# Per-half semaphores for the rounded weight chunks, and a named constant for half the chunk count

A Trainium2 kernel in raw Bass, reviewed for correctness before it was run.

## The reference

~~~python
import numpy as np
import jax
import jax.numpy as jnp
def _softmax(x, axis=-1):
    return jax.nn.softmax(x, axis=axis)
def _gelu(x):
    return jax.nn.gelu(x, approximate=True)
def _silu(x):
    return jax.nn.silu(x)
def _sigmoid(x):
    return jax.nn.sigmoid(x)
def _layernorm(x, axis=-1, eps=1e-05):
    m = jnp.mean(x, axis=axis, keepdims=True)
    v = jnp.var(x, axis=axis, keepdims=True)
    return (x - m) / jnp.sqrt(v + eps)
def _scatter_add(tgt, idx, src, axis=0):
    return tgt.at[idx].add(src)
def _segment_sum(src, seg, n):
    return jax.ops.segment_sum(src, seg, n)
kernel_name = 'mk_adaln_ffn_d1_seqx_r4_96a314'
def setup_inputs(seed: int=0):
    np.random.seed(seed)
    _w = jnp.asarray
    def _rec_inputs():
        import jax
        import jax.numpy as jnp
        _rk = jax.random.key(seed)
        x = -7.109e-05 + 0.9999 * jax.random.normal(jax.random.fold_in(_rk, 1), (32, 64, 512), jnp.float32)
        _lenS = 64 - jax.random.randint(jax.random.fold_in(_rk, 7), (32,), 0, max(1, 64 // 4) + 1, jnp.int32)
        _lenS2 = 64 - jax.random.randint(jax.random.fold_in(_rk, 8), (32,), 0, max(1, 64 // 4) + 1, jnp.int32)
        itok_B_1_198 = jax.random.randint(jax.random.fold_in(_rk, 11), (32,), 1, 199, jnp.int32)
        return (x, itok_B_1_198)
    x, itok_B_1_198 = _rec_inputs()
    def _L0_cond_setup():
        import jax, jax.numpy as jnp
        import numpy as np
        B, C, T = (128, 64, 512)
        S, D = (200, 64)
        key = jax.random.key(seed)
        k1, k2, k3 = jax.random.split(key, 3)
        x = jax.random.normal(k1, (B, C, T), dtype=jnp.float32)
        conditions = jax.random.randint(k2, (B,), 0, S, dtype=jnp.int64)
        weights = jax.random.normal(k3, (S, C, D), dtype=jnp.float32) / jnp.sqrt(jnp.float32(C))
        return {'x': x, 'conditions': conditions, 'weights': weights}
    _L0_cond_all = _L0_cond_setup()
    _L0_cond_in = {k: v for k, v in _L0_cond_all.items() if k in ('weights',)}
    del _L0_cond_all
    def _L0_ffn_setup():
        import jax, jax.numpy as jnp
        import numpy as np
        NUM_EXPERTS = 8
        TOP_K = 2
        key = jax.random.key(seed)
        ks = jax.random.split(key, 7)
        B, S, H, I, E = (4, 512, 512, 512, NUM_EXPERTS)
        sc = 0.02
        return {'hidden_states': jax.random.normal(ks[0], (B, S, H), dtype=jnp.float32), 'gate_w': jax.random.normal(ks[1], (E, H), dtype=jnp.float32) * sc, 'gate_b': jax.random.normal(ks[2], (E,), dtype=jnp.float32) * sc, 'w1': jax.random.normal(ks[3], (E, 2 * I, H), dtype=jnp.float32) * sc, 'b1': jax.random.normal(ks[4], (E, 2 * I), dtype=jnp.float32) * sc, 'w2': jax.random.normal(ks[5], (E, H, I), dtype=jnp.float32) * sc, 'b2': jax.random.normal(ks[6], (E, H), dtype=jnp.float32) * sc}
    _L0_ffn_all = _L0_ffn_setup()
    _L0_ffn_in = {k: v for k, v in _L0_ffn_all.items() if k in ('gate_w', 'gate_b', 'w1', 'b1', 'w2', 'b2')}
    del _L0_ffn_all
    return {'x': x, 'itok_B_1_198': itok_B_1_198, 'L0_cond_weights': _L0_cond_in['weights'], 'L0_ffn_gate_w': _L0_ffn_in['gate_w'], 'L0_ffn_gate_b': _L0_ffn_in['gate_b'], 'L0_ffn_w1': _L0_ffn_in['w1'], 'L0_ffn_b1': _L0_ffn_in['b1'], 'L0_ffn_w2': _L0_ffn_in['w2'], 'L0_ffn_b2': _L0_ffn_in['b2']}
def reference(x, itok_B_1_198, L0_cond_weights, L0_ffn_gate_w, L0_ffn_gate_b, L0_ffn_w1, L0_ffn_b1, L0_ffn_w2, L0_ffn_b2):
    import jax
    import jax.numpy as jnp
    def _L0_cond_ref(x, conditions, weights):
        import jax, jax.numpy as jnp
        import numpy as np
        B, C, T = (128, 64, 512)
        S, D = (200, 64)
        w = weights[conditions]
        return jnp.einsum('bct,bcd->bdt', x, w)
    def _L0_ffn_ref(hidden_states, gate_w, gate_b, w1, b1, w2, b2):
        import jax, jax.numpy as jnp
        import numpy as np
        NUM_EXPERTS = 8
        TOP_K = 2
        B, S, H = hidden_states.shape
        x = hidden_states.reshape(-1, H)
        logits = x @ gate_w.T + gate_b
        top_vals, top_idx = jax.lax.top_k(logits, TOP_K)
        routing = jax.nn.softmax(top_vals.astype(jnp.float32), axis=-1).astype(x.dtype)
        out = jnp.zeros_like(x)
        E = w1.shape[0]
        for e in range(E):
            h = x @ w1[e].T + b1[e]
            x_glu = h[:, 0::2]
            x_lin = h[:, 1::2]
            y = x_glu * jax.nn.sigmoid(1.702 * x_glu) * (x_lin + 1.0)
            ye = y @ w2[e].T + b2[e]
            we = jnp.sum(routing * (top_idx == e), axis=-1)
            out = out + ye * we[:, None]
        return out.reshape(B, S, H)
    x = x + _L0_ffn_ref(_L0_cond_ref(x, itok_B_1_198, L0_cond_weights), L0_ffn_gate_w, L0_ffn_gate_b, L0_ffn_w1, L0_ffn_b1, L0_ffn_w2, L0_ffn_b2)
    return x
_drawn_inputs = setup_inputs
def setup_inputs(seed=0):
    import zlib
    import numpy as np
    out = dict(_drawn_inputs(seed))
    spreads = {}
    factors = {'L0_ffn_gate_b': 3.649, 'L0_ffn_b1': 8.0, 'L0_ffn_b2': 3.97}
    for name, (base, spread) in spreads.items():
        noise = np.random.default_rng([zlib.crc32(name.encode()), seed]).standard_normal(out[name].shape)
        drawn = base * np.exp(spread * noise) if base else spread * noise
        out[name] = jnp.asarray(drawn.astype(out[name].dtype))
    for name, factor in factors.items():
        out[name] = (out[name] * factor).astype(out[name].dtype)
    return out
~~~

## The kernel before

This version passed the check below.

Parts that the change does not touch are left out, as marked.

~~~python
from contextlib import ExitStack
import concourse.bass as bass
from concourse import mybir
P = 128
ALU = mybir.AluOpType
ACT = mybir.ActivationFunctionType
F32 = mybir.dt.float32
F32R = mybir.dt.float32r
BF16 = mybir.dt.bfloat16
I32 = mybir.dt.int32
AX_X = mybir.AxisListType.X
RING = 2
B_RING = 3
CHUNKS = 6
FLOOR = -3.0e38
def adaln_moe_kernel(nc, x, cond, cond_w, gate_w, gate_b, ffn_w, ffn_b, cond_rows, x0_rows, out):
    TOKENS, H = x.shape
    B = cond.shape[0]
    C = TOKENS // B
    E = ffn_w.shape[0]
    K = H // P
    I = H
    NT = TOKENS // P
    SLOTS = (2 * TOKENS + E * (P - 1)) // P
    NS = SLOTS + 1
    NP = 2 * NT
    GLU, LIN, DOWN = 0, K * I, 2 * K * I
    WLEN = 2 * K * I + K * H
    BG, BL, BD = 0, I, 2 * I
    BLEN = 2 * I + H
    NX = 8
    TX = NT // NX
    NG = 4
    TG = NT // NG
    X0_RING = 3 * TG
    EARLY = 2
    RANK_AT = 4
    GROUP = 4
    NXT = 2 * GROUP
    PIECE = WLEN // CHUNKS
    A_LOADS = 16 * CHUNKS // 2
    B_LOADS = 16 * CHUNKS // 2 + 16
    E_BITS, S_BITS = (E - 1).bit_length(), SLOTS.bit_length()
    AT_A = E_BITS
    AT_B = AT_A + 1
    AT_LIVE = AT_B + 1
    AT_END = AT_LIVE + 1
    AT_FIRST = AT_END + 1
    AT_BEFORE = AT_FIRST + S_BITS
    DVE_START = 3
    assert B == 2 * NT and C == 64 and ffn_w.shape[2] == WLEN and ffn_b.shape[1] == BLEN
    with ExitStack() as ctx:
        def sb(name, shape, dt=F32):
            return ctx.enter_context(nc.sbuf_tensor(name, shape, dt))
        def psum(name, shape):
            return ctx.enter_context(nc.psum_tensor(name, shape, F32))
        def sem(name):
            return ctx.enter_context(nc.semaphore(name))
        ident = sb("ident", [P, P])
        before = sb("before", [P, P], BF16)
        ones = sb("ones", [P, P], BF16)
        row_id = sb("row_id", [P, P])
        slot_id = sb("slot_id", [P, NS])
        rev_id = sb("rev_id", [P, E])
        fill_id = sb("fill_id", [P, NT])
        earlier = sb("earlier", [P, E, E])
        pad_id = sb("pad_id", [P, 1])
        cond_sb = sb("cond_sb", [B, 1], I32)
        w_diag = sb("w_diag", [P, NT, P])
        gw = sb("gw", [P, K, E])
        gw_split = sb("gw_split", [P, K, 2, E], F32R)
        gb = sb("gb", [P, E])
        gated = sb("gated", [P, NT, 2, E])
        xg8 = sb("xg8", [P, NT, E])
        logits = sb("logits", [P, NT, E])
        rest = sb("rest", [P, NT, E])
        hit = sb("hit", [P, NT, E])
        key = sb("key", [P, NT, E])
        best = sb("best", [P, 2, NT])
        pick = sb("pick", [P, 2, NT])
        chosen = sb("chosen", [P, 2, NT, E])
        gap = sb("gap", [P, NT])
        egap = sb("egap", [P, NT])
        den = sb("den", [P, NT])
        den_a = sb("den_a", [P, NT])
        share = sb("share", [P, NP])
        share_hi = sb("share_hi", [P, NP], F32R)
        mask = sb("mask", [P, NT + 1, E], BF16)
        full = sb("full", [P, E, NT])
        tiles_of = sb("tiles_of", [P, E])
# ... lines 91 to 101 left out
        with ExitStack() as early:
            cond_mats = early.enter_context(nc.sbuf_tensor("cond_mats", [B, C * C], F32))
# ... lines 104 to 122 left out
        BI = sb("BI", [P, B_RING * BLEN])
        raw = sb("raw", [P, WLEN])
        with ExitStack() as early:
            early.enter_context(nc.sbuf_tensor("first_half", [P, 2 * WLEN], F32))
            x_sb = early.enter_context(nc.sbuf_tensor("x_sb", [P, NT, H], F32))
            with ExitStack() as first:
                gated_x = first.enter_context(nc.sbuf_tensor("gated_x", [2 * E, NT * P], F32))
            slot_values = early.enter_context(nc.sbuf_tensor("slot_values", [P, NP, 3, NS], F32R))
        W = sb("W", [P, RING * 2 * WLEN], F32R)
        x_hi = W[:, 0:NXT * H].rearrange("p (n h) -> p n h", h=H)
        x_lo = W[:, NXT * H:2 * NXT * H].rearrange("p (n h) -> p n h", h=H)
        with ExitStack() as early:
            x0_sb = early.enter_context(nc.sbuf_tensor("x0_sb", [P, X0_RING, H], F32))
# ... lines 136 to 155 left out
        ps_rank = psum("ps_rank", [P, (NT + 1) * E])
        ps_log = psum("ps_log", [P, NT * E])
        ps_x0 = [ps_glu, ps_lin]
        ps_turn = [ps_xT, ps_yT, ps_z]
        ps_gated = [ps_glu, ps_lin]
        ps_tab = ps_gate
        NPS = len(ps_turn)
        s_cond = sem("s_cond")
        s_gate = sem("s_gate")
        s_x = [sem(f"s_x_part{n}") for n in range(NX)]
        s_wz = sem("s_wz")
        s_wg = sem("s_wg")
        s_wr = sem("s_wr")
        s_wd = sem("s_wd")
        s_const = sem("s_const")
        s_gws = sem("s_gws")
        s_turn = sem("s_turn")
        s_hi = sem("s_hi")
        s_lo = sem("s_lo")
        s_gx = sem("s_gx")
        s_gated = sem("s_gated")
        s_back = sem("s_back")
        s_xg8 = sem("s_xg8")
        s_x0 = sem("s_x0")
        s_x0c = sem("s_x0c")
        s_log = sem("s_log")
        s_rows = [sem(f"s_rows{n}") for n in range(NG)]
        s_pad = sem("s_pad")
        s_init = sem("s_init")
        s_gap = sem("s_gap")
        s_egap = sem("s_egap")
        s_mask = sem("s_mask")
        s_rank = sem("s_rank")
        s_slot_hot = sem("s_slot_hot")
        s_row_hot = sem("s_row_hot")
        s_hot = sem("s_hot")
        s_hot2 = sem("s_hot2")
        s_tab = sem("s_tab")
        s_route = sem("s_route")
        s_meta = sem("s_meta")
        s_dve = sem("s_dve")
        s_pool = sem("s_pool")
        loaded_a = sem("loaded_a")
        loaded_b = sem("loaded_b")
        gathered = sem("gathered")
        xT_made = sem("xT_made")
        xT_rounded = sem("xT_rounded")
        xT_ready = sem("xT_ready")
        split_hi = sem("split_hi")
        split_dve = sem("split_dve")
        split_pool = sem("split_pool")
        glu_made = sem("glu_made")
        lin_made = sem("lin_made")
        g_ready = sem("g_ready")
        sig_ready = sem("sig_ready")
        part_ready = sem("part_ready")
        y_ready = sem("y_ready")
        yT_made = sem("yT_made")
        yT_rounded = sem("yT_rounded")
        yT_ready = sem("yT_ready")
        z_made = sem("z_made")
        zb_ready = sem("zb_ready")
        zw_ready = sem("zw_ready")
        scattered = sem("scattered")
        s_last = sem("s_last")
        at_ready = sem("at_ready")
        turns = sem("turns")
        x_t = x.rearrange("(n p) h -> p n h", p=P)
        x0_t = x0_rows[0:TOKENS, :].rearrange("(n p) h -> p n h", p=P)
        out_t = out[0:TOKENS, :].rearrange("(n p) h -> p n h", p=P)
        w_parts = ffn_w.rearrange("e p (c n) -> e p c n", c=CHUNKS)
        raw_parts = raw[:].rearrange("p (c n) -> p c n", c=CHUNKS)
        pairs = cond_rows.rearrange("(n two) (c d) -> two c n d", two=2, d=C)
        N_CONST = 12
        INITS = 16 * (NG + 1)
        def word_of(eng, s):
            return eng.value_load(meta[0:1, bass.ds(s, 1)], min_val=0, max_val=(E << AT_BEFORE) - 1)
        def as_word(eng, register):
            return eng.snap(register, min_val=0, max_val=(E << AT_BEFORE) - 1)
        def bits(eng, word, at, n):
            return eng.snap((word >> at) & ((1 << n) - 1), min_val=0, max_val=(1 << n) - 1)
        def expert(eng, word):
            return bits(eng, word, 0, E_BITS)
        def expert_before(eng, word):
            return bits(eng, word, AT_BEFORE, E_BITS)
        def place_of_w(eng, e):
            return eng.snap((e & (RING - 1)) * (2 * WLEN), min_val=0, max_val=(RING - 1) * 2 * WLEN)
        def next_place_of_w(eng, e):
            return eng.snap(((e + 1) & (RING - 1)) * (2 * WLEN), min_val=0, max_val=(RING - 1) * 2 * WLEN)
        def place_of_b(eng, e):
            return eng.snap((e % B_RING) * BLEN, min_val=0, max_val=(B_RING - 1) * BLEN)
        def spread_values(eng, c):
            h = slice(c * NT, (c + 1) * NT)
            nas = [P, NT, 3, NS]
            return eng.tensor_tensor(slot_values[:, h, :, :], slot_hot[:, h, :].unsqueeze(2).to_broadcast(nas),
                                     values[:, h, :].unsqueeze(3).to_broadcast(nas), ALU.mult)
        block = ctx.enter_context(nc.Block())
        @block.sync
        def _(sp):
            sp.dma_start(cond_sb[:], cond).then_inc(s_cond, 16)
            def load_x(n):
                sp.dma_start(x_sb[:, n * TX:(n + 1) * TX, :], x_t[:, n * TX:(n + 1) * TX, :]).then_inc(s_x[n], 16)
            for n in range(NX // 2 + 1):
                load_x(n)
            sp.wait_ge(s_wg, 16)
            sp.dma_start(cond_rows, cond_mats[:]).then_inc(s_wr, 16)
            for n in range(NX // 2 + 1, NX):
                load_x(n)
            sp.wait_ge(s_wr, 16)
            sp.wait_ge(s_wz, 1)
            for half in range(2):
                rows = slice(half * C, (half + 1) * C)
                sp.dma_start(w_diag[rows, :, rows], pairs[half]).then_inc(s_wd, 16)
            def load(e, c):
                half, n, of = [(loaded_a, c, A_LOADS), (loaded_b, c - CHUNKS // 2, B_LOADS)][c >= CHUNKS // 2]
                sp.wait_ge(half, e * of + n * 16)
                sp.dma_start(raw_parts[:, c, :], w_parts[e, :, c, :]).then_inc(half, 16)
            def load_biases(e):
                at = (e % B_RING) * BLEN
                sp.wait_ge(loaded_b, e * B_LOADS + B_LOADS - 16)
                sp.dma_start(BI[:, at:at + BLEN], ffn_b[e].partition_broadcast(P)).then_inc(loaded_b, 16)
            for c in range(CHUNKS):
                sp.dma_start(raw_parts[:, c, :], w_parts[0, :, c, :]).then_inc([loaded_a, loaded_b][c >= CHUNKS // 2], 16)
            sp.dma_start(BI[:, 0:BLEN], ffn_b[0].partition_broadcast(P)).then_inc(loaded_b, 16)
            for n in range(NX):
                sp.wait_ge(s_x[n], 16)
            def start_out(n):
                sp.dma_start(out_t[:, n * TG:(n + 1) * TG, :], x_sb[:, n * TG:(n + 1) * TG, :]).then_inc(s_init, 16)
            for n in range(NG - 1):
                start_out(n)
            sp.wait_ge(split_pool, 2)
            sp.wait_ge(s_rows[NG - 1], 16)
            load(1, 0)
            load(1, 1)
            sp.wait_ge(gathered, 16)
            start_out(NG - 1)
            sp.dma_start(out[TOKENS:TOKENS + P, :], x_sb[:, 0, :]).then_inc(s_init, 16)
            for e in range(1, E):
                for c in range(CHUNKS):
                    if e == 1:
                        if c < 2:
                            continue
                    elif c < 4:
                        sp.wait_ge(split_dve, DVE_START + 4 * (e - 2) + c + 1)
                    else:
                        sp.wait_ge(split_pool, 2 * (e - 1) + c - 3)
                    load(e, c)
                load_biases(e)
            sp.wait_ge(loaded_a, A_LOADS * E)
            sp.wait_ge(loaded_b, B_LOADS * E)
            sp.wait_ge(s_init, INITS)
        @block.gpsimd
        def _(pool):
            nc.gpsimd.memset(ident[:], 0.0).then_inc(s_pool, 1)
            nc.gpsimd.memset(ones[:], 1.0).then_inc(s_pool, 1)
            nc.gpsimd.memset(earlier[:], 1.0).then_inc(s_pool, 1)
            pool.wait_ge(s_pool, 3)
            nc.gpsimd.affine_select(out=ident[:], in_=ident[:], compare_op=ALU.not_equal, fill=1.0, base=0,
                                    pattern=[[-1, P]], channel_multiplier=1).then_inc(s_const, 1)
            pool.wait_ge(s_cond, 16)
            nc.gpsimd.indirect_dma_start(
                out=cond_mats[:], out_offset=None, in_=cond_w.rearrange("s c d -> s (c d)"),
                in_offset=bass.IndirectOffsetOnAxis(ap=cond_sb[:, 0:1], axis=0)).then_inc(s_wg, 16)
            nc.gpsimd.memset(w_diag[:], 0.0).then_inc(s_wz, 1)
            nc.gpsimd.affine_select(out=before[:], in_=ones[:], compare_op=ALU.is_gt, fill=0.0, base=0,
                                    pattern=[[1, P]], channel_multiplier=-1).then_inc(s_const, 1)
            nc.gpsimd.affine_select(out=earlier[:], in_=earlier[:], compare_op=ALU.is_gt, fill=0.0, base=0,
                                    pattern=[[1, E], [-1, E]], channel_multiplier=0).then_inc(s_const, 1)
            def iota(t, pattern, base=0, mult=0):
                nc.gpsimd.iota(t, pattern=pattern, base=base, channel_multiplier=mult,
                               allow_small_or_imprecise_dtypes=True).then_inc(s_const, 1)
            iota(row_id[:], [[1, P]])
            iota(values[:, :, 0], [[0, 2], [P, NT]], base=1, mult=1)
            iota(slot_id[:], [[1, NS]])
            iota(rev_id[:], [[-1, E]], base=E)
            iota(fill_id[:], [[P, NT]])
            iota(pad_id[:], [[0, 1]], base=TOKENS + 1, mult=1)
            def low_first(c):
                at = c * PIECE
                pool.wait_ge(split_hi, c + 1)
                return nc.gpsimd.tensor_tensor(W[:, WLEN + at:WLEN + at + PIECE], raw[:, at:at + PIECE],
                                               W[:, at:at + PIECE].bitcast(F32), ALU.subtract)
            for c in range(CHUNKS):
                last = low_first(c)
            last.then_inc(split_pool, 2)
            pool.wait_ge(s_slot_hot, 1)
            spread_values(nc.gpsimd, 1).then_inc(s_hot2, 1)
            pool.wait_ge(s_route, 1)
            for n in range(NG):
                pool.wait_ge(s_rows[n], 16)
            pool.wait_ge(s_pad, 16)
            def gather(s):
                nc.gpsimd.tensor_copy(gather_at[:], tokens[:, bass.ds(s, 1)]).then_inc(at_ready, 1)
            def scatter(s):
                nc.gpsimd.tensor_copy(scatter_at[:], tokens[:, bass.ds(s, 1)]).then_inc(at_ready, 1)
            def start_gather():
                nc.gpsimd.indirect_dma_start(
                    out=xg[:], out_offset=None, in_=x0_rows[:, :],
                    in_offset=bass.IndirectOffsetOnAxis(ap=gather_at[:, 0:1], axis=0)).then_inc(gathered, 16)
            def start_scatter(done):
                nc.gpsimd.indirect_dma_start(
                    out=out[:, :], out_offset=bass.IndirectOffsetOnAxis(ap=scatter_at[:, 0:1], axis=0),
                    in_=zw[:], in_offset=None, compute_op=ALU.add).then_inc(done, 16)
            def split_down(word):
                with pool.If(bits(pool, word, AT_B, 1)):
                    e = expert(pool, word)
                    to = next_place_of_w(pool, e)
                    for c in (4, 5):
                        pool.wait_ge(split_hi, e * CHUNKS + (CHUNKS + c + 1))
                        nc.gpsimd.tensor_tensor(W[:, bass.ds(to + (WLEN + c * PIECE), PIECE)], raw[:, c * PIECE:(c + 1) * PIECE],
                                                W[:, bass.ds(to + c * PIECE, PIECE)].bitcast(F32),
                                                ALU.subtract).then_inc(split_pool, 1)
            for s in range(3):
                if s > 0:
                    pool.wait_ge(xT_made, s)
                gather(s)
                pool.wait_ge(at_ready, s + 1)
                start_gather()
            pool.wait_ge(s_meta, 1)
            split_down(word_of(pool, 0))
            pool.wait_ge(s_init, INITS)
            next_word = pool.alloc_register("next_word")
            word_back_1 = pool.alloc_register("word_back_1")
            word_back_2 = pool.alloc_register("word_back_2")
            pool.reg_load(next_word, meta[0:1, 3:4])
            pool.reg_load(word_back_1, meta[0:1, 2:3])
            pool.reg_load(word_back_2, meta[0:1, 1:2])
            with pool.Fori(3, NS) as s:
                word, word_2 = as_word(pool, next_word), as_word(pool, word_back_2)
                pool.reg_mov(word_back_2, word_back_1)
                pool.reg_mov(word_back_1, next_word)
                with pool.If(bits(pool, word, AT_LIVE, 1)):
                    pool.wait_ge(xT_made, s)
                    gather(s)
                    pool.wait_ge(at_ready, s * 2 - 2)
                    pool.sem_inc(turns, 1)
                    start_gather()
                    pool.wait_ge(zw_ready, s - 2)
                    scatter(s - 3)
                    pool.wait_ge(at_ready, s * 2 - 1)
                    pool.sem_inc(turns, 1)
                    start_scatter(scattered)
                    pool.reg_load(next_word, meta[0:1, bass.ds(s + 1, 1)])
                    split_down(word_2)
                    pool.wait_ge(scattered, s * 16 - 32)
                with pool.If(bits(pool, word, AT_END, 1)):
                    pool.wait_ge(xT_made, s)
                    gather(s)
                    pool.wait_ge(at_ready, s * 2 - 2)
                    pool.sem_inc(turns, 1)
                    start_gather()
                    pool.reg_mov(next_word, 0)
                    split_down(word_2)
                    for back in (3, 2, 1):
                        pool.wait_ge(zw_ready, s + (1 - back))
                        scatter(s - back)
                        pool.wait_ge(at_ready, s * 2 + (2 - back))
                        pool.sem_inc(turns, 1)
                        start_scatter([scattered, s_last][back == 1])
                        if back > 1:
                            pool.wait_ge(scattered, s * 16 + 16 * (1 - back))
            pool.wait_ge(s_last, 16)
        @block.scalar
        def _(act):
            act.dma_start(gw[:], gate_w).then_inc(s_gate, 16)
            act.dma_start(gb[:], gate_b.partition_broadcast(P)).then_inc(s_gate, 16)
            def copy_gated(g):
                act.wait_ge(s_gx, g + 1)
                nc.scalar.copy(gated_x[:, g * GROUP * P:(g + 1) * GROUP * P], ps_gated[g % 2][0:2 * E, :]).then_inc(s_gated, 1)
            for i in range(NT):
                act.wait_ge(s_turn, i + 1)
                if i >= NXT:
                    act.wait_ge(s_gx, (i - NXT) // GROUP + 1)
                nc.scalar.copy(x_hi[:, i % NXT, :], ps_turn[i % NPS][:]).then_inc(s_hi, 1)
                if i >= 2 * GROUP - 1 and i % GROUP == GROUP - 1:
                    copy_gated(i // GROUP - 1)
            copy_gated(NT // GROUP - 1)
            def exp_gap():
                act.wait_ge(s_gap, 1)
                nc.scalar.activation(egap[:], gap[:], ACT.Exp).then_inc(s_egap, 1)
                nc.scalar.activation(den_a[:], gap[:], ACT.Sigmoid)
            def round_first(c):
                act.wait_ge([loaded_a, loaded_b][c >= CHUNKS // 2], [A_LOADS, B_LOADS][c >= CHUNKS // 2])
                nc.scalar.copy(W[:, c * PIECE:(c + 1) * PIECE], raw[:, c * PIECE:(c + 1) * PIECE]).then_inc(split_hi, 1)
            for i in range(NT):
                if i == EARLY:
                    for c in range(CHUNKS // 2):
                        round_first(c)
                    act.dma_start(x0_rows[TOKENS:TOKENS + P, :], x_sb[:, 0, :]).then_inc(s_pad, 16)
                if i == RANK_AT:
                    exp_gap()
                act.wait_ge(s_x0, i + 1)
                if i >= X0_RING and i % TG == 0:
                    act.wait_ge(s_rows[(i - X0_RING) // TG], 16)
                nc.scalar.copy(x0_sb[:, i % X0_RING, :], ps_x0[i % 2][:]).then_inc(s_x0c, 1)
                if EARLY <= i < EARLY + CHUNKS // 2:
                    round_first(i - EARLY + CHUNKS // 2)
                if i % TG == TG - 1:
                    n, at = i // TG, (i // TG) * TG % X0_RING
                    act.wait_ge(s_x0c, i + 1)
                    act.dma_start(x0_t[:, n * TG:(n + 1) * TG, :], x0_sb[:, at:at + TG, :]).then_inc(s_rows[n], 16)
            def copy_xT(s_plus_1):
                act.wait_ge(xT_made, s_plus_1)
                nc.scalar.copy(xT_hi[:], ps_xT[:]).then_inc(xT_rounded, 1)
            def sigmoid(s_plus_1):
                act.wait_ge(g_ready, s_plus_1)
                nc.scalar.activation(sig[:], g[:], ACT.Sigmoid, scale=1.702).then_inc(sig_ready, 1)
            def copy_yT(s_plus_1):
                act.wait_ge(yT_made, s_plus_1)
                nc.scalar.copy(yT_hi[:], ps_yT[:]).then_inc(yT_rounded, 1)
            def round_chunks(s, word, flag, chunks):
                with act.If(bits(act, word, flag, 1)):
                    e = expert(act, word)
                    to = next_place_of_w(act, e)
                    if 0 in chunks:
                        act.wait_ge(loaded_a, e * A_LOADS + 2 * A_LOADS)
                        if s is not zero:
                            act.wait_ge(lin_made, s)
                    if 3 in chunks:
                        act.wait_ge(loaded_b, e * B_LOADS + 2 * B_LOADS)
                    act.wait_ge(s_init, INITS)
                    for c in chunks:
                        if c == 4 and s is not zero:
                            act.wait_ge(z_made, bits(act, word, AT_FIRST, S_BITS))
                        nc.scalar.copy(W[:, bass.ds(to + c * PIECE, PIECE)], raw[:, c * PIECE:(c + 1) * PIECE]).then_inc(split_hi, 1)
            def round_early(s, word):
                round_chunks(s, word, AT_A, (0,))
                round_chunks(s, word, AT_B, (3,))
            def round_late(s, word):
                round_chunks(s, word, AT_A, (1, 2))
                round_chunks(s, word, AT_B, (4, 5))
            def weigh(s, s_plus_1):
                act.wait_ge(zb_ready, s_plus_1)
                nc.scalar.mul(zw[:], zb[:], share_of[:, bass.ds(s, 1)]).then_inc(zw_ready, 1)
            act.wait_ge(s_route, 1)
            zero, one = 0, 1
            copy_xT(1)
            sigmoid(1)
            act.wait_ge(lin_made, 1)
            copy_xT(2)
            act.wait_ge(s_meta, 1)
            word = word_of(act, zero)
            round_chunks(zero, word, AT_A, (0, 1, 2))
            round_chunks(zero, word, AT_B, (3, 4, 5))
            word = word_of(act, one)
            copy_yT(1)
            sigmoid(2)
            round_early(one, word)
            act.wait_ge(lin_made, 2)
            copy_xT(3)
            round_late(one, word)
            weigh(0, 1)
            next_word = act.alloc_register("next_word")
            act.reg_load(next_word, meta[0:1, 2:3])
            with act.Fori(2, NS) as s:
                word = as_word(act, next_word)
                with act.If(bits(act, word, AT_LIVE, 1)):
                    act.wait_ge(z_made, s - 1)
                    copy_yT(s)
                    sigmoid(s + 1)
                    act.reg_load(next_word, meta[0:1, bass.ds(s + 1, 1)])
                    round_early(s, word)
                    act.wait_ge(lin_made, s + 1)
                    copy_xT(s + 2)
                    round_late(s, word)
                    act.wait_ge(scattered, s * 16 - 16)
                    weigh(s - 1, s)
                with act.If(bits(act, word, AT_END, 1)):
                    act.wait_ge(z_made, s - 1)
                    copy_yT(s)
                    act.reg_mov(next_word, 0)
                    act.wait_ge(scattered, s * 16 - 16)
                    weigh(s - 1, s)
        @block.tensor
        def _(pe):
# ... lines 531 to 581 left out
            def tabulate(c):
# ... lines 583 to 588 left out
                return last
            for i in range(EARLY, NT):
                if i == RANK_AT:
                    ranks()
# ... lines 593 to 605 left out
            def product(dst, hi, lo, w_at, at, done):
                for k in range(K):
                    part = slice(k * P, (k + 1) * P)
                    w_hi = W[:, bass.ds(w_at + (at + k * I), I)]
                    w_lo = W[:, bass.ds(w_at + (WLEN + at + k * I), I)]
                    nc.tensor.matmul(dst[:], hi[:, part], w_hi, start=(k == 0), stop=False)
                    nc.tensor.matmul(dst[:], hi[:, part], w_lo, start=False, stop=False)
# ... lines 613 to 642 left out
            with pe.Fori(2, NS) as s:
                word = as_word(pe, next_word)
                with pe.If(bits(pe, word, AT_LIVE, 1)):
# ... lines 646 to 654 left out
                    turn_x(s * 16 + 32)
                    pe.reg_load(next_word, meta[0:1, bass.ds(s + 1, 1)])
                    down_ready(before_e)
                    pe.wait_ge(yT_ready, s)
# ... lines 659 to 670 left out
        def _(dve):
# ... lines 672 to 763 left out
            link(v.tensor_tensor(packed[:], packed[:], at_end[:], ALU.add))
            link(v.scalar_tensor_tensor(out=packed[:], in0=first_of[:], scalar=float(1 << AT_FIRST), in1=packed[:],
                                        op0=ALU.mult, op1=ALU.add))
            link(v.scalar_tensor_tensor(out=packed[:, 1:], in0=expert_of[:, 0:NS - 1], scalar=float(1 << AT_BEFORE),
                                        in1=packed[:, 1:], op0=ALU.mult, op1=ALU.add))
            link(v.tensor_scalar(lasts[:], ends[:], -1.0, None, ALU.add))
            link(v.tensor_scalar(turn_a[:], ends[:], -2.0, None, ALU.add))
            link(v.tensor_tensor(turn_a[:], turn_a[:], base[0:1, :], ALU.max))
            link(v.tensor_scalar(turn_b[:], base[0:1, :], 1.0, None, ALU.add))
            link(v.tensor_tensor(turn_a[:], turn_a[:], turn_b[:], ALU.min))
            link(v.tensor_scalar(turn_b[:], base[0:1, :], 2.0, None, ALU.add))
            link(v.tensor_tensor(turn_b[:], turn_b[:], lasts[:], ALU.min))
            esf = [1, NS, E - 1]
            for half, turn_of, at in ((0, turn_a, AT_A), (1, turn_b, AT_B)):
                link(v.tensor_tensor(at_turn[:], slot_id[0:1, :].unsqueeze(2).to_broadcast(esf),
                                     turn_of[:, 0:E - 1].unsqueeze(1).to_broadcast(esf), ALU.is_equal))
                link(v.tensor_reduce(splits[:, half, :], at_turn[:], AX_X, ALU.max))
                link(v.scalar_tensor_tensor(out=[packed[:], meta[:, 0:NS]][half], in0=splits[:, half, :], scalar=float(1 << at),
                                            in1=packed[:], op0=ALU.mult, op1=ALU.add))
            v.memset(turn_a[:], 0.0).then_inc(s_meta, 1)
            v.memset(turn_b[:], 0.0).then_inc(split_dve, DVE_START)
            def glu(b_at, s_plus_1):
                dve.wait_ge(glu_made, s_plus_1)
                v.tensor_tensor(g[:], ps_glu[:], BI[:, bass.ds(b_at + BG, I)], ALU.add).then_inc(g_ready, 1)
            def linear(b_at, s_plus_1):
                dve.wait_ge(lin_made, s_plus_1)
                v.tensor_tensor(lin[:], ps_lin[:], BI[:, bass.ds(b_at + BL, I)], ALU.add).then_inc(part_ready, 1)
            def gate_g(s_plus_1):
                dve.wait_ge(sig_ready, s_plus_1)
                v.tensor_tensor(gs[:], g[:], sig[:], ALU.mult).then_inc(part_ready, 1)
            def join(parts):
                dve.wait_ge(part_ready, parts)
                v.scalar_tensor_tensor(out=y[:], in0=lin[:], scalar=1.0, in1=gs[:],
                                       op0=ALU.add, op1=ALU.mult).then_inc(y_ready, 1)
            def low_xT(s_plus_1):
                dve.wait_ge(xT_rounded, s_plus_1)
                v.tensor_tensor(xT_lo[:], ps_xT[:], xT_hi[:].bitcast(F32), ALU.subtract).then_inc(xT_ready, 1)
            def low_yT(s_plus_1):
                dve.wait_ge(yT_rounded, s_plus_1)
                v.tensor_tensor(yT_lo[:], ps_yT[:], yT_hi[:].bitcast(F32), ALU.subtract).then_inc(yT_ready, 1)
            def down(b_at, s_plus_1):
                dve.wait_ge(z_made, s_plus_1)
                v.tensor_tensor(zb[:], ps_z[:], BI[:, bass.ds(b_at + BD, H)], ALU.add).then_inc(zb_ready, 1)
            def low_chunks(word, flag, chunks):
                with dve.If(bits(dve, word, flag, 1)):
                    e = expert(dve, word)
                    to = next_place_of_w(dve, e)
                    for c in chunks:
                        dve.wait_ge(split_hi, e * CHUNKS + (CHUNKS + c + 1))
                        v.tensor_tensor(W[:, bass.ds(to + (WLEN + c * PIECE), PIECE)], raw[:, c * PIECE:(c + 1) * PIECE],
                                        W[:, bass.ds(to + c * PIECE, PIECE)].bitcast(F32), ALU.subtract).then_inc(split_dve, 1)
            low_xT(1)
            dve.wait_ge(s_meta, 1)
            word = word_of(dve, 0)
            b_at = 0
            glu(b_at, 1)
            linear(b_at, 1)
            low_xT(2)
            gate_g(1)
            join(2)
            low_chunks(word, AT_A, (0, 1))
            low_chunks(word, AT_B, (2, 3))
            word = word_of(dve, 1)
            b_at, last_at = place_of_b(dve, expert(dve, word)), 0
            glu(b_at, 2)
            low_yT(1)
            linear(b_at, 2)
            low_xT(3)
            gate_g(2)
            join(4)
            down(last_at, 1)
            low_chunks(word, AT_A, (0, 1))
            low_chunks(word, AT_B, (2, 3))
            next_word = dve.alloc_register("next_word")
            dve.reg_load(next_word, meta[0:1, 2:3])
            with dve.Fori(2, NS) as s:
                word = as_word(dve, next_word)
                with dve.If(bits(dve, word, AT_LIVE, 1)):
                    b_at = place_of_b(dve, expert(dve, word))
                    last_at = place_of_b(dve, expert_before(dve, word))
                    glu(b_at, s + 1)
                    low_yT(s)
                    linear(b_at, s + 1)
                    low_xT(s + 2)
                    gate_g(s + 1)
                    dve.reg_load(next_word, meta[0:1, bass.ds(s + 1, 1)])
                    join(s * 2 + 2)
                    dve.wait_ge(zw_ready, s - 1)
                    down(last_at, s)
                    low_chunks(word, AT_A, (0, 1))
                    low_chunks(word, AT_B, (2, 3))
                with dve.If(bits(dve, word, AT_END, 1)):
                    last_at = place_of_b(dve, expert_before(dve, word))
                    low_yT(s)
                    dve.reg_mov(next_word, 0)
                    dve.wait_ge(zw_ready, s - 1)
                    down(last_at, s)
def kernel(x, itok_B_1_198, L0_cond_weights, L0_ffn_gate_w, L0_ffn_gate_b, L0_ffn_w1, L0_ffn_b1, L0_ffn_w2, L0_ffn_b2):
# ... lines 862 to 864 left out
    B, C, H = x.shape
    E = L0_ffn_w1.shape[0]
    K = H // P
# ... lines 868 to 882 left out
    ins = [nc.dram_tensor(n, a.shape, mybir.dt.from_np(a.dtype), kind="ExternalInput").ap() for n, a in arrays.items()]
    cond_rows = nc.dram_tensor("cond_rows", (B, C * C), F32, kind="Internal").ap()
    x0_rows = nc.dram_tensor("x0_rows", (B * C + P, H), F32, kind="Internal").ap()
    out = nc.dram_tensor("out", (B * C + P, H), F32, kind="ExternalOutput").ap()
# ... lines 887 to 890 left out
~~~

## The change

Each expert's weights arrive in six chunks. ScalarE rounds each chunk to float32r, then VectorE or GpSimd subtracts to form the low part. The change replaces the one rounding counter with one counter per half, so that chunks 0 to 2 and chunks 3 to 5 are counted separately, as their loads already are. A wait then depends only on the order of rounding within its own half, whichever way the two halves interleave. `HALF` replaces the repeated `CHUNKS // 2`.

~~~diff
--- before.py
+++ after.py
@@ -36,11 +36,12 @@
     EARLY = 2
     RANK_AT = 4
     GROUP = 4
     NXT = 2 * GROUP
+    HALF = CHUNKS // 2
     PIECE = WLEN // CHUNKS
-    A_LOADS = 16 * CHUNKS // 2
-    B_LOADS = 16 * CHUNKS // 2 + 16
+    A_LOADS = 16 * HALF
+    B_LOADS = 16 * HALF + 16
     E_BITS, S_BITS = (E - 1).bit_length(), SLOTS.bit_length()
     AT_A = E_BITS
     AT_B = AT_A + 1
     AT_LIVE = AT_B + 1
@@ -200,9 +201,9 @@
         gathered = sem("gathered")
         xT_made = sem("xT_made")
         xT_rounded = sem("xT_rounded")
         xT_ready = sem("xT_ready")
-        split_hi = sem("split_hi")
+        split_hi = [sem("split_hi_a"), sem("split_hi_b")]
         split_dve = sem("split_dve")
         split_pool = sem("split_pool")
         glu_made = sem("glu_made")
         lin_made = sem("lin_made")
@@ -266,17 +267,17 @@
             for half in range(2):
                 rows = slice(half * C, (half + 1) * C)
                 sp.dma_start(w_diag[rows, :, rows], pairs[half]).then_inc(s_wd, 16)
             def load(e, c):
-                half, n, of = [(loaded_a, c, A_LOADS), (loaded_b, c - CHUNKS // 2, B_LOADS)][c >= CHUNKS // 2]
+                half, n, of = [(loaded_a, c, A_LOADS), (loaded_b, c - HALF, B_LOADS)][c // HALF]
                 sp.wait_ge(half, e * of + n * 16)
                 sp.dma_start(raw_parts[:, c, :], w_parts[e, :, c, :]).then_inc(half, 16)
             def load_biases(e):
                 at = (e % B_RING) * BLEN
                 sp.wait_ge(loaded_b, e * B_LOADS + B_LOADS - 16)
                 sp.dma_start(BI[:, at:at + BLEN], ffn_b[e].partition_broadcast(P)).then_inc(loaded_b, 16)
             for c in range(CHUNKS):
-                sp.dma_start(raw_parts[:, c, :], w_parts[0, :, c, :]).then_inc([loaded_a, loaded_b][c >= CHUNKS // 2], 16)
+                sp.dma_start(raw_parts[:, c, :], w_parts[0, :, c, :]).then_inc([loaded_a, loaded_b][c // HALF], 16)
             sp.dma_start(BI[:, 0:BLEN], ffn_b[0].partition_broadcast(P)).then_inc(loaded_b, 16)
             for n in range(NX):
                 sp.wait_ge(s_x[n], 16)
             def start_out(n):
@@ -331,9 +332,9 @@
             iota(fill_id[:], [[P, NT]])
             iota(pad_id[:], [[0, 1]], base=TOKENS + 1, mult=1)
             def low_first(c):
                 at = c * PIECE
-                pool.wait_ge(split_hi, c + 1)
+                pool.wait_ge(split_hi[c // HALF], c % HALF + 1)
                 return nc.gpsimd.tensor_tensor(W[:, WLEN + at:WLEN + at + PIECE], raw[:, at:at + PIECE],
                                                W[:, at:at + PIECE].bitcast(F32), ALU.subtract)
             for c in range(CHUNKS):
                 last = low_first(c)
@@ -360,9 +361,9 @@
                 with pool.If(bits(pool, word, AT_B, 1)):
                     e = expert(pool, word)
                     to = next_place_of_w(pool, e)
                     for c in (4, 5):
-                        pool.wait_ge(split_hi, e * CHUNKS + (CHUNKS + c + 1))
+                        pool.wait_ge(split_hi[c // HALF], e * HALF + (HALF + c % HALF + 1))
                         nc.gpsimd.tensor_tensor(W[:, bass.ds(to + (WLEN + c * PIECE), PIECE)], raw[:, c * PIECE:(c + 1) * PIECE],
                                                 W[:, bass.ds(to + c * PIECE, PIECE)].bitcast(F32),
                                                 ALU.subtract).then_inc(split_pool, 1)
             for s in range(3):
@@ -434,23 +435,23 @@
                 act.wait_ge(s_gap, 1)
                 nc.scalar.activation(egap[:], gap[:], ACT.Exp).then_inc(s_egap, 1)
                 nc.scalar.activation(den_a[:], gap[:], ACT.Sigmoid)
             def round_first(c):
-                act.wait_ge([loaded_a, loaded_b][c >= CHUNKS // 2], [A_LOADS, B_LOADS][c >= CHUNKS // 2])
-                nc.scalar.copy(W[:, c * PIECE:(c + 1) * PIECE], raw[:, c * PIECE:(c + 1) * PIECE]).then_inc(split_hi, 1)
+                act.wait_ge([loaded_a, loaded_b][c // HALF], [A_LOADS, B_LOADS][c // HALF])
+                nc.scalar.copy(W[:, c * PIECE:(c + 1) * PIECE], raw[:, c * PIECE:(c + 1) * PIECE]).then_inc(split_hi[c // HALF], 1)
             for i in range(NT):
                 if i == EARLY:
-                    for c in range(CHUNKS // 2):
+                    for c in range(HALF):
                         round_first(c)
                     act.dma_start(x0_rows[TOKENS:TOKENS + P, :], x_sb[:, 0, :]).then_inc(s_pad, 16)
                 if i == RANK_AT:
                     exp_gap()
                 act.wait_ge(s_x0, i + 1)
                 if i >= X0_RING and i % TG == 0:
                     act.wait_ge(s_rows[(i - X0_RING) // TG], 16)
                 nc.scalar.copy(x0_sb[:, i % X0_RING, :], ps_x0[i % 2][:]).then_inc(s_x0c, 1)
-                if EARLY <= i < EARLY + CHUNKS // 2:
-                    round_first(i - EARLY + CHUNKS // 2)
+                if EARLY <= i < EARLY + HALF:
+                    round_first(i - EARLY + HALF)
                 if i % TG == TG - 1:
                     n, at = i // TG, (i // TG) * TG % X0_RING
                     act.wait_ge(s_x0c, i + 1)
                     act.dma_start(x0_t[:, n * TG:(n + 1) * TG, :], x0_sb[:, at:at + TG, :]).then_inc(s_rows[n], 16)
@@ -476,9 +477,9 @@
                     act.wait_ge(s_init, INITS)
                     for c in chunks:
                         if c == 4 and s is not zero:
                             act.wait_ge(z_made, bits(act, word, AT_FIRST, S_BITS))
-                        nc.scalar.copy(W[:, bass.ds(to + c * PIECE, PIECE)], raw[:, c * PIECE:(c + 1) * PIECE]).then_inc(split_hi, 1)
+                        nc.scalar.copy(W[:, bass.ds(to + c * PIECE, PIECE)], raw[:, c * PIECE:(c + 1) * PIECE]).then_inc(split_hi[c // HALF], 1)
             def round_early(s, word):
                 round_chunks(s, word, AT_A, (0,))
                 round_chunks(s, word, AT_B, (3,))
             def round_late(s, word):
@@ -808,9 +809,9 @@
                 with dve.If(bits(dve, word, flag, 1)):
                     e = expert(dve, word)
                     to = next_place_of_w(dve, e)
                     for c in chunks:
-                        dve.wait_ge(split_hi, e * CHUNKS + (CHUNKS + c + 1))
+                        dve.wait_ge(split_hi[c // HALF], e * HALF + (HALF + c % HALF + 1))
                         v.tensor_tensor(W[:, bass.ds(to + (WLEN + c * PIECE), PIECE)], raw[:, c * PIECE:(c + 1) * PIECE],
                                         W[:, bass.ds(to + c * PIECE, PIECE)].bitcast(F32), ALU.subtract).then_inc(split_dve, 1)
             low_xT(1)
             dve.wait_ge(s_meta, 1)
~~~

## The check

The check is the build for the chip, then a run in the instruction-level simulator with its race detector on. The run must end, and the outputs must be finite and agree with the reference within bounds. The ways it can end:

A. it passes
B. a data race: two accesses to the same memory (SBUF, PSUM or DRAM) that nothing orders, a PSUM bank conflict among them
C. a semaphore race: a wait that different increments can meet, or an increment or clear that is not ordered with a wait and can change what the wait sees
D. deadlock or hang: instructions wait on each other for ever, whether the build finds the cycle, the simulator stops, or the run times out
E. NaN or inf turns up in an output or on the way
F. wrong values: finite, but they differ from the reference by more than the check allows
G. a read of memory that was never written or still holds another tile's data, or an access out of bounds
H. the build refuses the kernel: no space, an operand or instruction that the hardware rules do not allow, or a check of the builder such as low-precision accumulation
I. the chip stops the program with an error

## The review, before the run

**Constants.** `CHUNKS = 6`, so `HALF = 3`, `A_LOADS = 48` and `B_LOADS = 64`, as before. `c // HALF` is 0 for chunks 0–2 and 1 for 3–5, the same selection as `c >= CHUNKS // 2`. The DMA increments and waits in `load` therefore keep their values.

**Increments.** Only ScalarE raises `split_hi`.
- `round_first` raises `split_hi[0]` for chunks 0, 1, 2 at `i == EARLY`. It raises `split_hi[1]` for 3, 4, 5 at `i` = 2, 3, 4 through `round_first(i - EARLY + HALF)`. Each ends at 3.
- `round_chunks` for the expert after `e` adds three to each. Half A goes 0, then (1, 2) through `AT_A`. Half B goes 3, then (4, 5) through `AT_B`.
- With eight experts both semaphores end at 3 + 7·3 = 24.

**Waits.**
- `low_first` waits for `c % HALF + 1`, giving 1, 2, 3 on each semaphore.
- `low_chunks` and `split_down` wait for `e * HALF + (HALF + c % HALF + 1)`. For `e = 0` that is 4, 5, 6 on A for chunks 0, 1, 2 and 4, 5, 6 on B for 3, 4, 5. For `e = 6` the largest is 18 + 6 = 24, which is reached.
- VectorE handles chunk 2 under `AT_B` though ScalarE rounds it under `AT_A`. It waits on A for `3e + 6`, which is exactly chunk 2's increment.

**Interleaving of the halves.** `turn_a = min(max(ends-2, base), base+1)` and `turn_b = min(base+2, ends-1)`. With two or more tiles, A's turn precedes B's and the rounding order is 0, 1, 2, 3, 4, 5. With one tile both flags fall on the same word and, from slot 1 on, the order becomes 0, 3, 1, 2, 4, 5. A single counter would let chunk 3's increment satisfy the wait for chunk 1. With two counters each half is still in order, so the new counting is correct in both cases.

**WAR on `W`.** ScalarE waits for `lin_made` before chunk 0 and for `z_made` before chunk 4, then writes. Low-part writers reach the same ordering through an increment issued later in ScalarE's program order. The B semaphore carries this too, because the `lin_made` waits stand earlier in the same instruction stream. Pool's chunks 4 and 5 follow the `z_made` wait.

**Reuse of `raw`.** `load(e, c)` waits on `split_dve` for c < 4 and on `split_pool` otherwise. Each subtraction still waits for its own chunk's rounding, so both readers of `raw` are finished. For expert 1, `split_pool >= 2` comes after all six `low_first` calls, which wait for 3 on both semaphores.

**Alias of `x_hi`/`x_lo` with `W`.** The first rounding still comes after ScalarE's `s_x0` waits. `low_first(3)` now depends on B alone, but B's first increment is later in ScalarE's stream than all of A's. Nothing is released earlier.

**Deadlock.** For separate turns, each new wait names the same rounding copy as before. For a shared turn, the roundings do not wait for the subtractions of the same expert. No cycle is added.

**Semaphore race.** Each semaphore has one incrementing engine, in program order, and nothing clears it. No two engines can meet the same wait.

**Build.** One more semaphore leaves the total well under the Trainium skill overview's 256 per core. `e * HALF + const` is the same form of register expression as `e * CHUNKS + const`. The equal expressions for chunks 0 and 3 sit in separate `If` bodies with their own `snap` of `e`.

**Numerics.** No operand, shape or operation changes.

**Least trusted place.** The omitted TensorE lines could still pass `split_hi` as one semaphore, which would fail at build. TensorE needs the low parts as well, since `product` reads `w_hi` and `w_lo` together. `split_dve` and `split_pool` already cover those and imply the high parts. The `DVE_START = 3` offset fits waits of that kind.

Chances: A 94%, B 1%, C 1%, D 1%, E 0.3%, F 0.5%, G 0.2%, H 1.8%, I 0.2%.

Forecast: A.

## The result

The version passed the check.

## Why

The version passed the check, and so did the version before it. The counting below is by reading; no instruction trace is shown.

**Counts.** Each chunk has one ScalarE copy with one increment, `.then_inc(split_hi[c // HALF], 1)`. `round_first` brings each half to 3, and every later expert adds 3. For the expert after `e`, the half therefore goes from `3e + 3` to `3e + 6`. The waits use `e * HALF + (HALF + c % HALF + 1)`, which gives `3e + 4`, `3e + 5` and `3e + 6`. The last case, `e = 6`, needs 24, and 24 is the final value.

Two slips here would have hung the run.
- Without `% HALF`, chunk 3 of expert 1 would wait for 7 on the second semaphore. Rounding expert 1 brings that semaphore only to 6. VectorE would stop before raising `split_dve` to 7, while `load(2, 3)` waits for exactly that value. ScalarE could then never round expert 2's second half, so no further increment could come.
- With `e * CHUNKS` kept, `e = 1` would ask for 6 + 4 = 10 for chunk 0. The first semaphore stands at only 9 once expert 2 is rounded.

**Order inside a half.** `round_early` rounds chunk 0 and then 3 if both flags are set. `round_late` then rounds 1, 2 and 4, 5. Within each half the order is ascending on every path, so a value of `3e + 5` on the first semaphore means chunk 1 is done. ScalarE alone increments, in program order, and nothing clears the counters.

**Chunk 2 crosses flags.** ScalarE rounds it under `AT_A`, and VectorE subtracts it under `AT_B`. The semaphore is chosen by `c // HALF`, not by the flag, so VectorE waits on the first semaphore. Choosing by flag would have made it wait on the wrong half.

**What the single counter lacked.** For a one-tile expert both turns fall on `base`. From slot 1 on, the rounding order is then 0, 3, 1, 2, 4, 5. The old wait for chunk 1, `6e + 8`, could be met by chunk 3's increment, so VectorE could read `W` before chunk 1 was rounded. The new counters remove that. With two or more tiles, the first half's turn comes first and the old counter was also correct.

**Write-after-read on `W`.** From slot 1 on, ScalarE waits for `lin_made` before chunk 0 and for `z_made` before chunk 4; the code skips both waits at slot 0. VectorE's and GpSimd's low-part writes wait for increments that come later in ScalarE's stream. Splitting the counter keeps this, because all increments of both halves still come from that one stream.

**Reuse of `raw`.** Loads wait on `split_dve` and `split_pool`, whose increments are unchanged. Each subtraction still follows its own chunk's copy.

**What the evidence does not settle.** No tile counts are shown. The old version's pass suggests that the checked data had no harmful one-tile expert. No run shown is known to have had a one-tile expert, under either version. The effect on speed is not shown either.

## On a chip

The ordering rests on increments attached to ScalarE's own copies; the PSUM page of the Trainium skill says such engine-attached updates fire on completion, which supports the same order on a chip. Nothing shown covers a chip run, its timing, or routing that gives an expert one tile.

## The review in hindsight

The forecast was right. The step that decided it was writing out the waits as 4, 5, 6 on each semaphore for `e = 0` and 24 for `e = 6`, then matching them with three increments per expert and half. The second deciding step was the order 0, 3, 1, 2, 4, 5 for a shared turn, which showed why the old counter was weak and why the new ones are not.

It also noticed that chunk 2 is rounded under one flag and subtracted under the other, the place where a per-half split could most easily pick the wrong semaphore.

One gap is real. The interleaving paragraph treats two or more tiles and one tile, but not zero. With `ends` equal to `base`, the quoted formulas give `turn_a = base` and `turn_b = base - 1`, so the turns are reversed. Whether that can happen depends on omitted lines, and the change does not touch it.

The doubt about an omitted user of `split_hi` was sensible; the pass shows that no such line breaks the build or the run.

## What to carry to other kernels

When one counter is split in two, recompute three things for every wait: which counter it names, the multiplier per round, and the offset within the part. Then check the first and last round with numbers. Where each item raises the counter itself, a counting wait says "this item is done" only if that item's increment is among those counted on every control path, so list the order for the shortest case too, such as two flags falling on one slot. A pass of the older version does not show that its counter was safe for data that was not run.
